# A change to a kernel

A Trainium2 kernel in raw Bass for eight cores. Each change is traced through the code before it is run; then its result is given, and at the end why.

## The inputs

From the reference program:

~~~python
kernel_name = 'mk_seq_postln_d1_jaxref_1024_f8151c'
def setup_inputs(seed: int = 0):
    np.random.seed(seed)
    _w = jnp.asarray
    def _L0_attn_setup():
        import jax, jax.numpy as jnp
        import numpy as np
        B, T = (4, 2048)
        D_MODEL = 1024
        N_HEADS = 8
        HEAD_DIM = 256
        KV_LRANK = 64
        def _orthogonalize_per_head(w):
            chunks = w.reshape(N_HEADS, HEAD_DIM, D_MODEL)
            def ns(m):
                A = m @ m.T
                Bm = 1.5 * jnp.eye(HEAD_DIM, dtype=m.dtype) - 0.5 * A
                return Bm @ m
            return jax.vmap(ns)(chunks).reshape(w.shape)
        key = jax.random.key(seed)
        ks = jax.random.split(key, 6)
        def lin(k, out_dim, in_dim):
            bound = 1.0 / np.sqrt(in_dim)
            return jax.random.uniform(k, (out_dim, in_dim), jnp.float32, -bound, bound)
        Wq = _orthogonalize_per_head(lin(ks[0], N_HEADS * HEAD_DIM, D_MODEL))
        return {'x': jax.random.normal(ks[1], (B, T, D_MODEL), jnp.float32), 'Wq': Wq, 'Wkv_down': lin(ks[2], KV_LRANK, D_MODEL), 'Wk_up': lin(ks[3], N_HEADS * HEAD_DIM, KV_LRANK), 'Wv_up': lin(ks[4], N_HEADS * HEAD_DIM, KV_LRANK), 'Wo': lin(ks[5], D_MODEL, N_HEADS * HEAD_DIM)}
    _L0_attn_in = _L0_attn_setup()
    def _L0_ffn_setup():
        import jax, jax.numpy as jnp
        import numpy as np
        LORA_DIM = 16
        LORA_TOKEN_INDEX = 1
        B, S, D, H = (4, 2048, 1024, 4096)
        key = jax.random.key(seed)
        ks = jax.random.split(key, 6)
        x = jax.random.normal(ks[0], (B, S, D), dtype=jnp.float32)
        W1 = jax.random.normal(ks[1], (H, D), dtype=jnp.float32) * 0.02
        b1 = jnp.zeros((H,), dtype=jnp.float32)
        W2 = jax.random.normal(ks[2], (D, H), dtype=jnp.float32) * 0.02
        b2 = jnp.zeros((D,), dtype=jnp.float32)
        scale = jnp.asarray(0.001, dtype=jnp.float32)
        return {'x': x, 'W1': W1, 'b1': b1, 'W2': W2, 'b2': b2, 'scale': scale}
    _L0_ffn_in = _L0_ffn_setup()
    _d = {
        "L0_attn_x": _L0_attn_in["x"],
        "L0_attn_Wq": _L0_attn_in["Wq"],
        "L0_attn_Wkv_down": _L0_attn_in["Wkv_down"],
        "L0_attn_Wk_up": _L0_attn_in["Wk_up"],
        "L0_attn_Wv_up": _L0_attn_in["Wv_up"],
        "L0_attn_Wo": _L0_attn_in["Wo"],
        "L0_ffn_W1": _L0_ffn_in["W1"],
        "L0_ffn_b1": _L0_ffn_in["b1"],
        "L0_ffn_W2": _L0_ffn_in["W2"],
        "L0_ffn_b2": _L0_ffn_in["b2"],
        "L0_ffn_scale": _L0_ffn_in["scale"],
    }
    _x0 = _d["L0_attn_x"]
    _d["L0_attn_x"] = jax.random.normal(jax.random.fold_in(jax.random.key(seed), 1), (8, 2048, 1024), dtype=_x0.dtype)
    del _x0
    return _d
~~~

## The kernel

This version passes the check below. Parts that the changes do not touch are left out, as marked.

~~~python
import numpy as np
import concourse.bass as bass
import concourse.mybir as mybir
from concourse.bass_utils import run_bass_kernel_spmd
F32 = mybir.dt.float32
F32R = mybir.dt.float32r
BF16 = mybir.dt.bfloat16
AF = mybir.ActivationFunctionType
ALU = mybir.AluOpType
AX = mybir.AxisListType
D, T, H, LR, FF = 1024, 2048, 8, 64, 4096
DC = D // 128
QBS = 512
NQB = T // QBS
KC = T // 128
HCN = FF // 128
LN_EPS = 1e-5
U_CLAMP = 80.0
AL = 64.0
NU = 256
NM = 2 * HCN
NT = 32
HS = 5
def ge(e, sem, v):
    if v > 0:
        e.wait_ge(sem, v)
def u_on_act(n):
    return n % 8 in (0, 2, 3, 5, 6)
N_ACT_U = [sum(u_on_act(i) for i in range(n + 1)) for n in range(NU)]
N_DVE_U = [sum(not u_on_act(i) for i in range(n + 1)) for n in range(NU)]
# ... lines 31 to 33 left out
def build_nc():
    nc = bass.Bass("TRN2", target_bir_lowering=False, detect_race_conditions=False)
    def din(name, shape):
        return nc.dram_tensor(name, shape, F32, kind="ExternalInput").ap()
# ... lines 38 to 49 left out
    out = nc.dram_tensor("out", [T, D], F32, kind="ExternalOutput").ap()
    z1d = nc.dram_tensor("z1d", [T, D], F32, kind="Internal").ap()
    evd = nc.dram_tensor("evd", [4, 4, 256], F32, kind="Internal").ap()
    base = 16640
    def at(name, shape, dt, off):
        return nc.alloc_sbuf_tensor_at(name, shape, dt, offset=base + off)
# ... lines 56 to 62 left out
    mv = at("mv", [128, 8, 2], F32, 2816)
    rsd = at("rsd", [128, 8], F32, 2880)
    lnv = at("lnv", [128, 8], F32, 2912)
    sclc = at("sclc", [128, 1], F32, 2944)
    kmx = at("kmx", [128, 4], F32, 2976)
# ... lines 68 to 70 left out
    QS = at("QS", [128, NQB, H, QBS], F32R, 3584)
    WQ = at("WQ", [128, 2, 4, D], F32, 3584)
    AT = at("AT", [128, 4, D], F32, 36352)
    WKU = at("WKU", [128, 16, 128], F32, 52736)
    ZM = at("ZM", [128, 2, DC, 2, 512], F32R, 3584)
    KST = at("KST", [128, T], F32R, 69120)
    KVT = at("KVT", [128, KC, 2, 192], F32R, 77312)
    AM = at("AM", [128, 2, DC, 512], F32R, 101888)
    XM = at("XM", [128, 12, 2, 512], F32R, 134656)
    XR = at("XR", [128, 4, 2, 512], F32, 183808)
    KVS = at("KVS", [64, 2, 512], F32, 200192)
    WKV = at("WKV", [128, DC, LR], F32, 204288)
    WKM = at("WKM", [128, 2, DC, LR], F32R, 206336)
    SQK = at("SQK", [128, 2, 512], BF16, 200192)
    SQ = at("SQ", [128, 2, 512], BF16, 210432)
    KTD = at("KTD", [128, 512], F32, 134656)
    ET = at("ET", [128, 4, 1024], F32, 101888)
    EV = at("EV", [128, 4, 1024], F32R, 101888)
    EU = at("EU", [128, 3, 1024], F32R, 118272)
    DT = at("DT", [128, 512], F32, 130560)
    U32 = at("U32", [128, 512], F32, 132608)
    UM = at("UM", [128, 4, 2, 512], F32R, 134656)
    BT = at("BT", [128, 4, 2, D], F32R, 151040)
    XT = at("XT", [128, 4, D], F32, 183808)
    WO = at("WO", [128, 4, D], F32, 183808)
    ZS0 = at("ZS0", [128, 4, D], F32, 183808)
    WVU = at("WVU", [128, 16, 128], F32, 200192)
    HM = at("HM", [128, HS, 2, 1024], F32R, 69120)
# ... lines 99 to 104 left out
    ACC = at("ACC", [128, 8, D], F32, 151040)
    S = [nc.alloc_psum_tensor("S0", [128, 1024], F32), nc.alloc_psum_tensor("S1", [128, 1024], F32)]
    P4 = [nc.alloc_psum_tensor(f"P{i}", [128, 512], F32) for i in range(4)]
    PU = P4[0:3]
    PY = P4[3]
    def sem(name):
        return nc.alloc_semaphore(name)
# ... lines 112 to 131 left out
    a_exp, a_eu, a_den, a_ua, a_btu, a_rs = (sem("a_exp"), sem("a_eu"), sem("a_den"), sem("a_ua"), sem("a_btu"),
                                            sem("a_rs"))
    a_za, a_gelu, a_ha, a_w1u, a_w2u, a_r2 = (sem("a_za"), sem("a_gelu"), sem("a_ha"), sem("a_w1u"), sem("a_w2u"),
                                             sem("a_r2"))
    v_wk, v_av, v_xq, v_kst, v_km, v_qq, v_qm, v_kt, v_nb = (sem("v_wk"), sem("v_av"), sem("v_xq"), sem("v_kst"),
                                                          sem("v_km"), sem("v_qq"), sem("v_qm"), sem("v_kt"),
                                                          sem("v_nb"))
    v_eu, v_ev, v_rc, v_u32, v_uq, v_btv, v_r1, v_st, v_z, v_zc = (
        sem("v_eu"), sem("v_ev"), sem("v_rc"), sem("v_u32"), sem("v_uq"), sem("v_btv"), sem("v_r1"), sem("v_st"),
        sem("v_z"), sem("v_zc"))
    v_zq, v_w1f, v_w1v, v_w2f, v_w2v, v_hq, v_add, v_s2, v_n2 = (
        sem("v_zq"), sem("v_w1f"), sem("v_w1v"), sem("v_w2f"), sem("v_w2v"), sem("v_hq"), sem("v_add"),
        sem("v_s2"), sem("v_n2"))
    g_c, g_idn = sem("g_c"), sem("g_idn")
    def f(ap):
        return ap.bitcast(F32)
    def xslot(tb, c):
        return (tb * DC + c) % 12
    def z_out(tq, cp, m):
        h, r = tq // 2, (tq % 2) * 256
        return ZM[:, h, 2 * cp:2 * cp + 2, m, r:r + 256]
    def pv_head(n):
        return n // 8
    def hd(i):
        return PU[i % 3]
    def sync_program(e):
        e.dma_start(out=WKU[:], in_=wku).then_inc(s_c0, 16)
        e.dma_start(out=WKV[:], in_=wkv).then_inc(s_c0, 16)
        def load_wq(p):
            for j in range(4):
                e.dma_start(out=WQ[:, p % 2, j, :], in_=wq[p, :, j, :]).then_inc(s_wq[p % 2], 16)
        def load_x(k):
            tb, j = divmod(k, 4)
            ge(e, v_xq, 2 * (k - 4) + 2)
            e.dma_start(out=XR[:, k % 4, :, :], in_=xT[tb, :, 2 * j:2 * j + 2, :]).then_inc(s_x[k % 4], 16)
# ... lines 167 to 182 left out
        for p in range(4):
            if p == 0:
                e.wait_ge(v_xq, 32)
            else:
                e.wait_ge(pe_bt, 2 * p)
            for j in range(4):
                e.dma_start(out=WO[:, j, :], in_=wo[p, :, j, :]).then_inc(s_wo, 16)
        def load_xt(qi):
            for t in range(4):
                r = (qi * 4 + t) * 128
                e.dma_start(out=XT[:, t, :], in_=xtok[r:r + 128, :]).then_inc(s_xt, 16)
# ... lines 194 to 197 left out
        load_xt(1)
        def load_w1(m):
            hc = m % HCN
            s = m % 2
            if m == 0:
                e.wait_ge(pe_bt, 8)
                e.wait_ge(s_zst, 64)
            elif m == 1:
                e.wait_ge(pe_pv, 255)
            else:
                e.wait_ge(v_w1v, m - 1)
            e.dma_start(out=W1R[s][:], in_=w1[hc]).then_inc(s_w1[s], 16)
            tok = 1 + 2 * (hc // 8)
            src = z1d[tok:tok + 1, (hc % 8) * 128:(hc % 8 + 1) * 128]
            e.dma_start(out=e1b[:, s, :], in_=bass.AP(tensor=src.tensor, offset=src.offset,
                                                      ap=[[0, 128], [1, 128]])).then_inc(s_w1[s], 16)
        def load_w2(tau):
            g, half = divmod(tau % 16, 2)
            for k in range(4):
                if tau == 0:
                    if k == 0:
                        e.wait_ge(pe_pv, NU)
                else:
                    e.wait_ge(v_w2v, 4 * (tau - 1) + k + 1)
                e.dma_start(out=W2R[:, k, :], in_=w2[g, half, :, k, :]).then_inc(s_w2[k], 16)
        def load_e2(tau):
            g, half = divmod(tau % 16, 2)
            if tau < 2:
                e.wait_ge(v_uq, 16)
            else:
                e.wait_ge(v_w2f, 8 * (tau - 1))
            if tau == 0:
                e.wait_ge(s_evd, 256)
            for ii in range(2):
                src = evd[2 * half + ii, g // 2, :]
                e.dma_start(out=E2[:, tau % 2, ii * 256:(ii + 1) * 256],
                            in_=bass.AP(tensor=src.tensor, offset=src.offset,
                                        ap=[[0, 128], [1, 256]])).then_inc(s_e2[tau % 2], 16)
        load_w1(0)
        e.wait_ge(s_zst, 128)
        load_xt(2)
        e.wait_ge(s_zst, 192)
        for t in range(8):
            if t >= 4:
                e.wait_ge(pe_zb, 4 * (t // 2 - 1))
            e.dma_start(out=ZS0[:, t % 4, :], in_=z1d[t * 128:(t + 1) * 128, :]).then_inc(s_zs0[(t // 2) % 2], 16)
        load_w1(1)
        load_w2(0)
        e.wait_ge(pe_zb, 16)
        load_xt(3)
        load_e2(0)
        load_w1(2)
        load_e2(1)
        load_w1(3)
        load_w2(1)
        load_w1(4)
        for G in range(16):
            if G == 7:
                load_w1(33)
                load_w2(16)
                load_e2(16)
                load_w2(17)
                load_e2(17)
                load_w1(34)
                load_w1(35)
                load_w1(36)
                continue
            if G == 15:
                break
            load_w1(4 * G + 5)
            load_w1(4 * G + 6)
            load_w2(2 * G + 2)
            load_e2(2 * G + 2)
            load_w2(2 * G + 3)
            load_e2(2 * G + 3)
            load_w1(4 * G + 7)
            if G < 14:
                load_w1(4 * G + 8)
        for t in range(8):
            e.wait_ge(s_out[t], 32)
        e.nop()
    def tensor_program(e):
        def at_pair(p):
            e.wait_ge(s_wq[p % 2], 64 * (p // 2 + 1))
            if p == 0:
                e.wait_ge(s_c0, 32)
            ge(e, a_at, p - 1)
            for half in range(2):
                for j in range(4):
                    mm = e.matmul(S[p % 2][:, half * 512:(half + 1) * 512], WKU[:, 4 * p + j, :],
                                  WQ[:, p % 2, j, half * 512:(half + 1) * 512], start=(j == 0), stop=(j == 3))
            mm.then_inc(pe_at)
        def tr_pair(p):
            e.wait_ge(a_at, p + 1)
            if p == 0:
                e.wait_ge(g_idn, 2)
            for half in range(2):
                b = 2 * p + half
                ge(e, v_av, b - 1)
                for j in range(4):
                    c = 4 * half + j
                    mm = e.transpose(PU[b % 2][:, j * 128:(j + 1) * 128], AT[:, p, c * 128:(c + 1) * 128], idn[:])
                mm.then_inc(pe_tr)
        def kv(tb):
            if tb == 0:
                e.wait_ge(v_wk, 1)
                e.wait_ge(a_wk, 1)
            ge(e, v_kst, tb)
            ge(e, a_sqk, tb)
            ge(e, a_kvs, tb)
            for c in range(DC):
                s = xslot(tb, c)
                e.wait_ge(a_xa, tb * DC + c + 1)
                e.wait_ge(v_xq, tb * DC + c + 1)
                e.matmul(PY[0:64, :], WKM[:, 0, c, :], XM[:, s, 0, :], start=(c == 0), stop=False)
                mm = e.matmul(PY[0:64, :], WKM[:, 1, c, :], XM[:, s, 1, :], start=False, stop=(c == DC - 1))
            mm.then_inc(pe_kv)
        def kn_kt(tb):
            e.wait_ge(a_sqk, tb + 1)
            if tb == 0:
                e.wait_ge(g_c, 6)
            ge(e, v_km, tb)
            e.matmul(PU[2][:], masks[64:128, 1, :], SQK[64:128, tb % 2, :], start=True, stop=True).then_inc(pe_kn)
            e.wait_ge(a_kvs, tb + 1)
            for j in range(4):
                mm = e.transpose(S[1][:, tb * 256 + j * 64:tb * 256 + (j + 1) * 64],
                                 KVS[:, tb % 2, j * 128:(j + 1) * 128], idn[0:64, 0:64])
            mm.then_inc(pe_kt)
        def q(tb, p):
            n = 4 * tb + p
            if n < 2:
                e.wait_ge(v_av, 8)
            else:
                e.wait_ge(v_qq, 2 * (n - 1))
                e.wait_ge(a_sqq, n - 1)
# ... lines 333 to 339 left out
        def qn(n):
            e.wait_ge(a_sqq, n + 1)
            ge(e, v_qm, n)
            e.matmul(S[0][:, 0:512], masks[:, 0, :], SQ[:, n % 2, :], start=True, stop=True)
            e.matmul(S[0][:, 512:1024], masks[:, 1, :], SQ[:, n % 2, :], start=True, stop=True).then_inc(pe_qn)
# ... lines 345 to 378 left out
        def weighted(n):
            hi, kk = pv_head(n), n % 8
            o = 64 if hi % 2 == 0 else 0
            e.wait_ge(v_ev, n + 1)
            if u_on_act(n):
                e.wait_ge(a_eu, N_ACT_U[n])
            if n == 0:
                e.wait_ge(g_c, 6)
                e.wait_ge(v_kt, 4)
                e.wait_ge(a_kt, 2)
            if kk == 0 and hi >= 3:
                e.wait_ge(v_u32, 2 * ((hi - 3) // 2 + 1))
            for j in range(2):
# ... lines 392 to 397 left out
        def bt_half(p, half):
            i = 2 * p + half
            e.wait_ge(s_wo, 64 * (p + 1))
            if i == 0:
                e.wait_ge(s_wvu, 16)
            ge(e, v_btv, i)
            for j in range(4):
                mm = e.matmul(PY[:], WVU[:, 4 * p + j, :], WO[:, j, half * 512:(half + 1) * 512],
                              start=(j == 0), stop=(j == 3))
            mm.then_inc(pe_bt)
# ... lines 408 to 426 left out
        def z1_cols():
            e.wait_ge(v_z, 1)
            e.wait_ge(v_r1, 8)
            for c in range(DC):
                mm = e.transpose(PY[:, c * 32:(c + 1) * 32], XT[0:32, 0, c * 128:(c + 1) * 128], idn[0:32, 0:32])
            mm.then_inc(pe_z1)
        def zb(b, j):
            i = 16 * b + j
            if b == 0:
# ... lines 436 to 443 left out
                src = [ZS0[:, (2 * tq) % 4, :], ZS0[:, (2 * tq + 1) % 4, :]]
            else:
                tq, cp = ZB1[j]
                bank = S[(j // 2) % 2][:, (j % 2) * 512:(j % 2 + 1) * 512]
                if j < 4:
                    e.wait_ge(v_hq, HCN)
                    e.wait_ge(a_ha, HCN)
                else:
                    e.wait_ge(v_zq, i - 3)
                if cp == 0:
# ... lines 454 to 461 left out
        def ffn1(m):
# ... lines 463 to 471 left out
            for c in range(DC):
                for k in range(2):
                    for half in range(2):
                        mm = e.matmul(ps[:, half * 512:(half + 1) * 512], W1M[m % 2][:, k, c, :],
                                      ZM[:, half, c, k, :], start=(c == 0 and k == 0),
                                      stop=(c == DC - 1 and k == 1))
            mm.then_inc(pe_F)
        def ffn2(tau, t):
            i = 8 * tau + t
            G = tau // 2
# ... lines 482 to 486 left out
            if i < 4:
                e.wait_ge(v_r1, 32)
                e.wait_ge(v_u32, 32)
            else:
                e.wait_ge(v_add, i - 3)
            ps = P4[i % 4]
# ... lines 493 to 501 left out
        for n in range(NU + 1):
# ... lines 503 to 505 left out
            if n >= 1:
                weighted(n - 1)
            if qi == 0 and u >= 10 and (u - 10) % 12 in (0, 2) and u < 50:
                bt_half((u - 10) // 12, ((u - 10) % 12) // 2)
            if 1 <= qi <= 3 and 8 <= u <= 22 and u % 2 == 0:
                y_half(qi - 1, (u - 8) // 2)
            if qi == 1 and u == 32:
                z1_cols()
            if qi == 3 and 36 <= u <= 58 and u % 2 == 0:
                zb(0, (u - 36) // 2)
        for j in range(12, 16):
# ... lines 517 to 523 left out
        for G in range(16):
            if G not in (7, 15):
                ffn1(4 * G + 4)
            for t in range(8):
                ffn2(2 * G, t)
                if G == 7 and t in (0, 1, 4, 5):
                    j = 4 * (t // 4) + 2 * (t % 4)
                    zb(1, j)
                    zb(1, j + 1)
            for t in range(8):
                ffn2(2 * G + 1, t)
                if G == 7 and t in (0, 1, 4, 5):
                    j = 8 + 4 * (t // 4) + 2 * (t % 4)
                    zb(1, j)
# ... lines 538 to 544 left out
    def vector_program(e):
        def stt_q(o, a, x):
            return e.scalar_tensor_tensor(o, f(a), -(AL - 1.0), x, op0=ALU.mult, op1=ALU.add)
        def stt_v(o, w, u):
            return e.scalar_tensor_tensor(o, w, AL, f(u), op0=ALU.mult, op1=ALU.subtract)
        def av(b):
            p, half = divmod(b, 2)
            e.wait_ge(a_au, b + 1)
            cs = slice(4 * half, 4 * half + 4)
            pc = slice(p * 128, (p + 1) * 128)
            stt_v(AM[:, 1, cs, pc], PU[b % 2][:].rearrange("p (a b) -> p a b", a=4),
                  AM[:, 0, cs, pc]).then_inc(v_av)
        def xq(tb, c):
            i = tb * DC + c
            e.wait_ge(a_xa, i + 1)
            s = xslot(tb, c)
            stt_q(XM[:, s, 1, :], XM[:, s, 0, :], XR[:, (i // 2) % 4, i % 2, :]).then_inc(v_xq)
        def kst_v(tb):
            e.wait_ge(a_sqk, tb + 1)
            ts = slice(tb * 512, (tb + 1) * 512)
            stt_v(KST[64:128, ts], PY[0:64, :], KST[0:64, ts]).then_inc(v_kst)
        def km(tb):
            e.wait_ge(pe_kn, tb + 1)
            e.reduce_max(kmx[:, tb:tb + 1], PU[2][:], axis=AX.X).then_inc(v_km)
        def kt(i):
            e.wait_ge(a_kt, i + 1)
            src = S[1][:, i * 512:(i + 1) * 512].rearrange("p (a b) -> p a b", a=8)
            ka = KVT[:, 8 * i:8 * i + 8, 0, 64:128]
            td = KTD[:].rearrange("p (a b) -> p a b", a=8)
            if i == 0:
                e.wait_ge(pe_q, 16)
            ge(e, v_kt, 2 * i)
            e.tensor_sub(td, src, f(ka)).then_inc(v_kt)
            e.wait_ge(v_kt, 2 * i + 1)
            e.scalar_tensor_tensor(KVT[:, 8 * i:8 * i + 8, 1, 64:128], td, AL - 1.0, src,
                                   op0=ALU.mult, op1=ALU.add).then_inc(v_kt)
        def q_evac(n):
            tb, p = divmod(n, 4)
            e.wait_ge(a_sqq, n + 1)
            stt_q(QS[64:128, tb, 2 * p, :], QS[0:64, tb, 2 * p, :], PU[n % 2][0:64, :]).then_inc(v_qq)
            stt_q(QS[64:128, tb, 2 * p + 1, :], QS[0:64, tb, 2 * p + 1, :], PU[n % 2][64:128, :]).then_inc(v_qq)
        def qm(n):
            tb, p = divmod(n, 4)
            e.wait_ge(pe_qn, n + 1)
            e.reduce_max(qmx[:, 8 * tb + 2 * p:8 * tb + 2 * p + 2],
                         S[0][:].rearrange("p (a b) -> p a b", a=2), axis=AX.X).then_inc(v_qm)
# ... lines 591 to 599 left out
        for tb in range(NQB):
            kst_v(tb)
            for p in range(4):
                n = 4 * tb + p
                q_evac(n)
                if tb < 3 and p in (1, 3):
                    for c in range(4 if p == 3 else 0, 8 if p == 3 else 4):
                        xq(tb + 1, c)
                if p == 0:
# ... lines 609 to 621 left out
        def unit(n):
            x = ET[:, n % 4, :]
            if not u_on_act(n):
                e.wait_ge(a_exp, n + 1)
                ge(e, pe_pv, n - 2)
                e.tensor_scalar_mul(EU[:, n % 3, :], x, (AL - 1.0) / AL).then_inc(v_eu)
                e.wait_ge(v_eu, N_DVE_U[n])
            else:
                e.wait_ge(a_eu, N_ACT_U[n])
            e.tensor_sub(EV[:, n % 4, :], x, f(EU[:, n % 3, :])).then_inc(v_ev)
        def recip(P, k):
            if k == 0:
                e.wait_ge(a_den, 2 * P + 2)
            cs = slice(k * 128, (k + 1) * 128)
            e.reciprocal(DT[:, cs], DT[:, cs]).then_inc(v_rc)
        def u32(P):
            e.wait_ge(v_rc, 4 * P + 4)
            ge(e, a_ua, P)
            ge(e, v_uq, P)
            for h in range(2):
                ps = slice(h * 64, h * 64 + 64)
                e.tensor_mul(U32[ps, :], hd(2 * P + h)[ps, :], DT[ps, :]).then_inc(v_u32)
        def uq(P):
            e.wait_ge(a_ua, P + 1)
            stt_q(UM[:, P % 4, 1, :], UM[:, P % 4, 0, :], U32[:]).then_inc(v_uq)
        def epilogue(P, k):
            if 2 <= k <= 5:
                recip(P, k - 2)
            if k == 5:
                u32(P)
            if k == (8 if P % 4 == 0 else 6):
                uq(P)
        def btv(i):
            p, half = divmod(i, 2)
            e.wait_ge(a_btu, i + 1)
            hs = slice(half * 512, (half + 1) * 512)
            stt_v(BT[:, p, 1, hs], PY[:], BT[:, p, 0, hs]).then_inc(v_btv)
        def r1(qi, j):
            t, half = divmod(j, 2)
            i = 8 * qi + j
            hs = slice(half * 512, (half + 1) * 512)
            e.wait_ge(pe_y, i + 1)
            e.wait_ge(s_xt, 64 * (qi + 1))
            e.tensor_add(XT[:, t, hs], PY[:], XT[:, t, hs]).then_inc(v_r1)
            e.wait_ge(v_r1, i + 1)
            e.bn_stats(bst[:, t, half, :], XT[:, t, hs]).then_inc(v_st)
            if half == 1:
                e.wait_ge(v_st, 13 * qi + 3 * t + 2)
                e.bn_aggr(mv[:, t, :], bst[:, t, :, :]).then_inc(v_st)
        def var_eps(qi):
            e.wait_ge(v_st, 13 * qi + 12)
            e.tensor_scalar_add(rsd[:, 0:4], mv[:, 0:4, 1], LN_EPS).then_inc(v_st)
        def z_norm(qi, t):
            e.wait_ge(a_rs, 2 * (qi + 1))
            e.tensor_scalar(XT[:, t, :], XT[:, t, :], mv[:, t, 0:1], lnv[:, t:t + 1],
                            op0=ALU.subtract, op1=ALU.mult).then_inc(v_z)
        def z_cols():
            e.wait_ge(pe_z1, 1)
            e.wait_ge(s_c1, 32)
            e.tensor_scalar(oddc[:], PY[:, 0:256].rearrange("p (c t) -> p c t", c=8)[:, :, 2:18:2],
                            sclc[:], None, op0=ALU.mult).then_inc(v_zc)
        def zq(i):
            b, j = divmod(i, 16)
            tq, cp = (ZB0 if b == 0 else ZB1)[j]
            bank = PY[:] if b == 0 else S[(j // 2) % 2][:, (j % 2) * 512:(j % 2 + 1) * 512]
            e.wait_ge(a_za, i + 1)
            stt_q(z_out(tq, cp, 1), z_out(tq, cp, 0), bank.rearrange("p (a b) -> p a b", a=2)).then_inc(v_zq)
        def w1_fold(m):
            hc, s = m % HCN, m % 2
            e.wait_ge(s_w1[s], 32 * (m // 2 + 1))
            if m == 0:
                e.wait_ge(v_zc, 1)
            for c in range(DC):
                fold = e.scalar_tensor_tensor(W1R[s][:, c, :], e1b[:, s, :],
                                              oddc[:, c, hc // 8:hc // 8 + 1], W1R[s][:, c, :],
                                              op0=ALU.mult, op1=ALU.add)
            fold.then_inc(v_w1f)
        def w1_v(m):
            s = m % 2
            e.wait_ge(a_w1u, m + 1)
            stt_v(W1M[s][:, 1, :, :], W1R[s][:], W1M[s][:, 0, :, :]).then_inc(v_w1v)
        def w2_fold(tau, k):
            g, half = divmod(tau % 16, 2)
            hc = 4 * g + k
            e.wait_ge(s_w2[k], 16 * (tau + 1))
            if k == 0:
                e.wait_ge(s_e2[tau % 2], 32 * (tau // 2 + 1))
            for ii in range(2):
                cs = slice(ii * 256, (ii + 1) * 256)
                j = 4 + 2 * half + ii
                e.scalar_tensor_tensor(W2R[:, k, cs], E2[:, tau % 2, cs], oddc[:, hc % 8, j:j + 1],
                                       W2R[:, k, cs], op0=ALU.mult, op1=ALU.add).then_inc(v_w2f)
        def w2_v(tau, k):
            e.wait_ge(a_w2u, 4 * tau + k + 1)
            stt_v(W2M[tau % 2][:, k, 1, :], W2R[:, k, :], W2M[tau % 2][:, k, 0, :]).then_inc(v_w2v)
        def w2_prep(tau):
            w2_fold(tau, 0)
            w2_fold(tau, 1)
            w2_v(tau, 0)
            w2_fold(tau, 2)
            w2_v(tau, 1)
            w2_fold(tau, 3)
            w2_v(tau, 2)
            w2_v(tau, 3)
        def hq(m):
            s = m % HS
            e.wait_ge(a_ha, m + 1)
            stt_q(HM[:, s, 1, :], HM[:, s, 0, :], S[m % 2][:]).then_inc(v_hq)
        def add(tau, t):
            i = 8 * tau + t
            b, half = tau // 16, tau % 2
            hs = slice(half * 512, (half + 1) * 512)
            e.wait_ge(pe_t, i + 1)
            if tau % 16 < 2 and half == 0:
                e.wait_ge(s_b2[t], 16 * (b + 1))
            e.tensor_add(ACC[:, t, hs], P4[i % 4][:], ACC[:, t, hs]).then_inc(v_add)
        def stats2(b, t):
            e.wait_ge(v_add, 8 * (16 * b + 15) + t + 1)
            for half in range(2):
                e.bn_stats(bst[:, t, half, :], ACC[:, t, half * 512:(half + 1) * 512]).then_inc(v_s2)
            e.wait_ge(v_s2, 32 * b + 4 * t + 2)
            e.bn_aggr(mv[:, t, :], bst[:, t, :, :]).then_inc(v_s2)
            e.wait_ge(v_s2, 32 * b + 4 * t + 3)
            e.tensor_scalar_add(rsd[:, t:t + 1], mv[:, t, 1:2], LN_EPS).then_inc(v_s2)
        def norm2(b, t):
            e.wait_ge(a_r2, 2 if b == 0 else 2 + 2 * (t + 1))
            e.tensor_scalar(ACC[:, t, :], ACC[:, t, :], mv[:, t, 0:1], lnv[:, t:t + 1],
                            op0=ALU.subtract, op1=ALU.mult).then_inc(v_n2)
        e.wait_ge(v_nb, 3)
        for n in range(NU):
            qi, u = divmod(n, 64)
            unit(n)
            if n >= 16:
                epilogue(n // 16 - 1, n % 16)
            if qi == 0 and u >= 11 and (u - 11) % 12 in (0, 2) and u < 51:
                btv(2 * ((u - 11) // 12) + ((u - 11) % 12) // 2)
            if qi >= 1 and 9 <= u <= 23 and u % 2 == 1:
                r1(qi - 1, (u - 9) // 2)
            if qi >= 1 and u == 24:
                var_eps(qi - 1)
            if qi >= 1 and 27 <= u <= 30:
                z_norm(qi - 1, u - 27)
            if qi == 1 and u == 33:
                z_cols()
            if qi == 3 and u == 31:
                w1_fold(0)
            if qi == 3 and u == 33:
                w1_v(0)
            if qi == 3 and 37 <= u <= 59 and u % 2 == 1:
                zq((u - 37) // 2)
        for i in range(12, 16):
            zq(i)
        for k in range(2, 6):
            epilogue(15, k)
        w1_fold(1)
        epilogue(15, 6)
        w1_v(1)
        hq(0)
        w1_fold(2)
        for j in range(2):
            r1(3, j)
        w1_v(2)
        for j in range(2, 5):
            r1(3, j)
        hq(1)
        w1_fold(3)
        for j in range(5, 8):
            r1(3, j)
        w1_v(3)
        var_eps(3)
        w2_prep(0)
        for t in range(4):
            z_norm(3, t)
        hq(2)
        w1_fold(4)
        w2_fold(1, 0)
        w1_v(4)
        w2_fold(1, 1)
        w2_v(1, 0)
        w2_fold(1, 2)
        w2_v(1, 1)
        w2_fold(1, 3)
        w2_v(1, 2)
        w2_v(1, 3)
        for G in range(16):
            b = G // 8
            hq(4 * G + 3)
            last = G % 8 == 7
            for t in range(8):
                add(2 * G, t)
                if not last:
                    if t == 0:
                        hq(4 * G + 4)
                    if t == 1:
                        w1_fold(4 * G + 5)
                    if t == 2:
                        w1_v(4 * G + 5)
                    if t == 4:
                        w1_fold(4 * G + 6)
                    if t == 5:
                        w1_v(4 * G + 6)
                elif G == 7:
                    if t in (1, 2, 5, 6):
                        j = 4 * (t // 4) + 2 * ((t - 1) % 4)
                        zq(16 + j)
                        zq(16 + j + 1)
                    if t == 3:
                        w1_fold(33)
                    if t == 4:
                        w1_v(33)
            for t in range(8):
                add(2 * G + 1, t)
                if not last:
                    if t == 0:
                        w2_fold(2 * G + 2, 0)
                    if t == 1:
                        w2_fold(2 * G + 2, 1)
                        w2_v(2 * G + 2, 0)
                    if t == 3:
                        w2_fold(2 * G + 2, 2)
                        w2_v(2 * G + 2, 1)
                    if t == 5:
                        w2_fold(2 * G + 2, 3)
                        w2_v(2 * G + 2, 2)
                    if t == 7:
                        w2_v(2 * G + 2, 3)
                elif G == 7:
                    stats2(0, t)
                    if t in (1, 2, 5, 6):
                        j = 8 + 4 * (t // 4) + 2 * ((t - 1) % 4)
                        zq(16 + j)
                        zq(16 + j + 1)
                else:
                    stats2(1, t)
                    if t >= 1:
                        norm2(1, t - 1)
            if G == 7:
                w2_prep(16)
                for t in range(8):
                    norm2(0, t)
                w2_prep(17)
                hq(32)
                w1_fold(34)
                w1_v(34)
                hq(33)
                w1_fold(35)
                w1_v(35)
                hq(34)
                w1_fold(36)
                w1_v(36)
            elif G < 15:
                w2_prep(2 * G + 3)
                hq(4 * G + 5)
                w1_fold(4 * G + 7)
                w1_v(4 * G + 7)
                hq(4 * G + 6)
                if G < 14:
                    w1_fold(4 * G + 8)
                    w1_v(4 * G + 8)
        norm2(1, 7)
    def scalar_program(e):
        def scaled(o, x, s):
            return e.activation(out=o, in_=x, func=AF.Copy, scale=s)
        def at_copy(p):
            e.wait_ge(pe_at, p + 1)
            scaled(AT[:, p, :], S[p % 2][:], 1.0 / 16.0).then_inc(a_at)
        def au(b):
            p, half = divmod(b, 2)
            e.wait_ge(pe_tr, b + 1)
            scaled(AM[:, 0, 4 * half:4 * half + 4, p * 128:(p + 1) * 128],
                   PU[b % 2][:].rearrange("p (a b) -> p a b", a=4), AL - 1.0).then_inc(a_au)
        def xa(tb, c):
            i = tb * DC + c
            k = i // 2
            if i % 2 == 0:
                e.wait_ge(s_x[k % 4], 16 * (k // 4 + 1))
            if i >= 12:
                ptb = (i - 12) // DC
                e.wait_ge(pe_q, 4 * (ptb + 1))
            scaled(XM[:, xslot(tb, c), 0, :], XR[:, k % 4, i % 2, :], 1.0 / AL).then_inc(a_xa)
        def kv_evac(tb):
            e.wait_ge(pe_kv, tb + 1)
            scaled(KST[0:64, tb * 512:(tb + 1) * 512], PY[0:64, :], AL - 1.0).then_inc(a_kst)
            ge(e, pe_kt, tb - 1)
            scaled(KVS[:, tb % 2, :], PY[0:64, :], 1.0).then_inc(a_kvs)
            ge(e, pe_kn, tb - 1)
            e.activation(out=SQK[64:128, tb % 2, :], in_=PY[0:64, :], func=AF.Square).then_inc(a_sqk)
        def q_evac(n):
            tb, p = divmod(n, 4)
            e.wait_ge(pe_q, n + 1)
            if n == 0:
                e.wait_ge(pe_tr, 8)
            scaled(QS[0:64, tb, 2 * p, :], PU[n % 2][0:64, :], 1.0 / AL).then_inc(a_qa)
            scaled(QS[0:64, tb, 2 * p + 1, :], PU[n % 2][64:128, :], 1.0 / AL).then_inc(a_qa)
            ge(e, pe_qn, n - 1)
            e.activation(out=SQ[:, n % 2, :], in_=PU[n % 2][:], func=AF.Square).then_inc(a_sqq)
        def kt_a(i):
            e.wait_ge(pe_kt, 2 * i + 2)
            if i == 0:
                e.wait_ge(g_c, 6)
            scaled(KVT[:, 8 * i:8 * i + 8, 0, 64:128],
                   S[1][:, i * 512:(i + 1) * 512].rearrange("p (a b) -> p a b", a=8), 1.0).then_inc(a_kt)
        e.wait_ge(s_c0, 32)
        scaled(WKM[:, 0, :, :], WKV[:], AL - 1.0).then_inc(a_wk)
        at_copy(0)
# ... lines 927 to 937 left out
        for tb in range(NQB):
            kv_evac(tb)
            for p in range(4):
                q_evac(4 * tb + p)
                if tb < 3 and p in (1, 3):
                    for c in range(4 if p == 3 else 0, 8 if p == 3 else 4):
                        xa(tb + 1, c)
        kt_a(0)
        kt_a(1)
        def exp(n):
            qi, h = n // 64, (n // 8) % 8
            e.wait_ge(pe_S, n + 1)
            ge(e, pe_pv, n - 3)
            if n == 0:
                e.wait_ge(v_nb, 3)
            e.activation(out=ET[:, n % 4, :], in_=S[n % 2][:], func=AF.Exp,
                         bias=nbias[:, 8 * qi + h:8 * qi + h + 1], scale=1.0).then_inc(a_exp)
        def eu(n):
            e.wait_ge(a_exp, n + 1)
            ge(e, pe_pv, n - 2)
            scaled(EU[:, n % 3, :], ET[:, n % 4, :], (AL - 1.0) / AL).then_inc(a_eu)
        def den(P, h):
            ge(e, v_u32, 2 * P)
            e.wait_ge(pe_pv, 16 * P + 8 * (h + 1))
            src = hd(2 * P + h)[64:128, :] if h == 0 else hd(2 * P + h)[0:64, :]
            scaled(DT[h * 64:h * 64 + 64, :], src, 1.0).then_inc(a_den)
        def ua(P):
            e.wait_ge(v_u32, 2 * P + 2)
            ge(e, pe_y, 8 * (P // 4))
            scaled(UM[:, P % 4, 0, :], U32[:], 1.0 / AL).then_inc(a_ua)
        def btu(i):
            p, half = divmod(i, 2)
            e.wait_ge(pe_bt, i + 1)
            scaled(BT[:, p, 0, half * 512:(half + 1) * 512], PY[:], AL - 1.0).then_inc(a_btu)
        def rstd(qi):
            e.wait_ge(v_st, 13 * qi + 13)
            e.activation(out=rsd[:, 4:8], in_=rsd[:, 0:4], func=AF.Ln).then_inc(a_rs)
            e.wait_ge(a_rs, 2 * qi + 1)
            ge(e, v_z, 4 * qi)
            e.activation(out=lnv[:, 0:4], in_=rsd[:, 4:8], func=AF.Exp, scale=-0.5).then_inc(a_rs)
        def za(i):
            b, j = divmod(i, 16)
            tq, cp = (ZB0 if b == 0 else ZB1)[j]
            bank = PY[:] if b == 0 else S[(j // 2) % 2][:, (j % 2) * 512:(j % 2 + 1) * 512]
            e.wait_ge(pe_zb, i + 1)
            if i == 0:
                e.wait_ge(pe_S, 192)
            if i == 12:
                e.wait_ge(pe_S, NU)
            if i == 16:
                e.wait_ge(pe_F, HCN)
            scaled(z_out(tq, cp, 0), bank.rearrange("p (a b) -> p a b", a=2), 1.0 / AL).then_inc(a_za)
        def gelu_h(m):
            b, hc, s = m // HCN, m % HCN, m % HS
            ps = S[m % 2]
            e.wait_ge(pe_F, m + 1)
            e.activation(out=ps[:], in_=ps[:], func=AF.Gelu, bias=b1s[:, hc:hc + 1]).then_inc(a_gelu)
            e.wait_ge(a_gelu, m + 1)
            if m >= HS:
                e.wait_ge(pe_t, 16 * ((m - HS) // 4 + 1))
            if m == 32:
                e.wait_ge(pe_zb, 32)
            scaled(HM[:, s, 0, :], ps[:], 1.0 / AL).then_inc(a_ha)
        def w1_u(m):
            s = m % 2
            e.wait_ge(v_w1f, m + 1)
            if m == 1:
                e.wait_ge(pe_pv, NU)
            ge(e, pe_F, m - 1)
            scaled(W1M[s][:, 0, :, :], W1R[s][:], AL - 1.0).then_inc(a_w1u)
        def w2_u(tau, k):
            e.wait_ge(v_w2f, 8 * tau + 2 * k + 2)
            if tau == 0:
                e.wait_ge(pe_y, 32)
            elif tau == 1:
                e.wait_ge(s_zst, 256)
            else:
                e.wait_ge(pe_t, 8 * (tau - 1))
            scaled(W2M[tau % 2][:, k, 0, :], W2R[:, k, :], AL - 1.0).then_inc(a_w2u)
        exp(0)
        for n in range(NU):
            qi, u = divmod(n, 64)
            if n + 1 < NU:
                exp(n + 1)
            if u_on_act(n):
                eu(n)
            P, k = n // 16, n % 16
            if k == 10:
                den(P, 0)
            if P >= 1 and k == 1:
                den(P - 1, 1)
            if P >= 1 and k == (8 if (P - 1) % 4 == 0 else 6):
                ua(P - 1)
            if qi == 0 and u >= 11 and (u - 11) % 12 in (0, 2) and u < 51:
                btu(2 * ((u - 11) // 12) + ((u - 11) % 12) // 2)
            if qi >= 1 and u == 25:
                rstd(qi - 1)
            if qi == 3 and u == 32:
                w1_u(0)
            if qi == 3 and 37 <= u <= 59 and u % 2 == 1:
                za((u - 37) // 2)
        for i in range(12, 16):
            za(i)
        den(15, 1)
        w1_u(1)
        ua(15)
        gelu_h(0)
        w1_u(2)
        gelu_h(1)
        w1_u(3)
        rstd(3)
        for k in range(4):
            w2_u(0, k)
        gelu_h(2)
        w1_u(4)
        for k in range(4):
            w2_u(1, k)
        for G in range(16):
            gelu_h(4 * G + 3)
            last = G % 8 == 7
            if not last:
                gelu_h(4 * G + 4)
                w1_u(4 * G + 5)
                w1_u(4 * G + 6)
                for k in range(4):
                    w2_u(2 * G + 2, k)
                for k in range(4):
                    w2_u(2 * G + 3, k)
                gelu_h(4 * G + 5)
                w1_u(4 * G + 7)
                gelu_h(4 * G + 6)
                if G < 14:
                    w1_u(4 * G + 8)
            elif G == 7:
                for i in range(16, 20):
                    za(i)
                w1_u(33)
                for i in range(20, 32):
                    za(i)
                for k in range(4):
                    w2_u(16, k)
                e.wait_ge(v_s2, 32)
                e.activation(out=lnv[:], in_=rsd[:], func=AF.Ln).then_inc(a_r2)
                e.wait_ge(a_r2, 1)
                e.activation(out=lnv[:], in_=lnv[:], func=AF.Exp, scale=-0.5).then_inc(a_r2)
                for k in range(4):
                    w2_u(17, k)
                gelu_h(32)
                w1_u(34)
                gelu_h(33)
                w1_u(35)
                gelu_h(34)
                w1_u(36)
            else:
                for t in range(8):
                    e.wait_ge(v_s2, 32 + 4 * t + 4)
                    e.activation(out=lnv[:, t:t + 1], in_=rsd[:, t:t + 1], func=AF.Ln).then_inc(a_r2)
                    e.wait_ge(a_r2, 2 + 2 * t + 1)
                    e.activation(out=lnv[:, t:t + 1], in_=lnv[:, t:t + 1], func=AF.Exp, scale=-0.5).then_inc(a_r2)
    def gpsimd_program(e):
        kt3 = f(KVT[:]).rearrange("p a b c -> p (a b) c")
        e.memset(idn[:], 0.0).then_inc(g_idn)
        e.wait_ge(g_idn, 1)
        e.affine_select(out=idn[:], in_=idn[:], compare_op=ALU.not_equal, fill=1.0, base=0,
                        pattern=[[-1, 128]], channel_multiplier=1).then_inc(g_idn)
        e.wait_ge(g_idn, 2)
        e.memset(masks[0:64, 0, :], 1.0).then_inc(g_c)
        e.wait_ge(g_c, 1)
        e.memset(masks[64:128, 0, :], 0.0).then_inc(g_c)
        e.wait_ge(g_c, 2)
        e.memset(masks[0:64, 1, :], 0.0).then_inc(g_c)
        e.wait_ge(g_c, 3)
        e.memset(masks[64:128, 1, :], 1.0).then_inc(g_c)
        e.wait_ge(g_c, 4)
        e.memset(kt3[:, :, 0:64], 1.0).then_inc(g_c)
        e.wait_ge(g_c, 5)
        e.memset(kt3[:, :, 128:192], 1.0).then_inc(g_c)
        for qi in range(NQB):
            for t in range(4):
                e.wait_ge(v_z, 4 * qi + t + 1)
                r = (qi * 4 + t) * 128
                e.dma_start(out=z1d[r:r + 128, :], in_=XT[:, t, :]).then_inc(s_zst, 16)
            if qi == 0:
                e.wait_ge(s_zst, 64)
                for i in range(4):
                    for r in range(4):
                        src = z1d[9 + 2 * i:10 + 2 * i, r:D:4]
                        e.dma_start(out=evd[i, r:r + 1, :], in_=src,
                                    allow_slow_non_contiguous=True).then_inc(s_evd, 16)
        def load_acc(b):
            for t in range(8):
                r = (8 * b + t) * 128
                if b == 1:
                    e.wait_ge(s_out[t], 16)
                e.dma_start(out=ACC[:, t, :], in_=z1d[r:r + 128, :]).then_inc(s_acc, 16)
            for t in range(8):
                e.wait_ge(s_acc, 16 * (8 * b + 8))
                e.dma_start(out=ACC[:, t, :], in_=bass.AP(tensor=b2r.tensor, offset=b2r.offset,
                                                         ap=[[0, 128], [1, D]]),
                            accum_op=ALU.add).then_inc(s_b2[t], 16)
        def store_out(b):
            for t in range(8):
                e.wait_ge(v_n2, 8 * b + t + 1)
                r = (8 * b + t) * 128
                e.dma_start(out=out[r:r + 128, :], in_=ACC[:, t, :]).then_inc(s_out[t], 16)
        e.wait_ge(pe_y, 32)
        load_acc(0)
        for tq in range(4):
            if tq == 0:
                e.wait_ge(pe_t, 14 * 8)
            else:
                e.wait_ge(pe_zb, 16 + 4 * tq)
            for tt in range(2):
                r = (8 + 2 * tq + tt) * 128
                e.dma_start(out=ZS1[:, tt, :], in_=z1d[r:r + 128, :]).then_inc(s_zs1, 16)
        store_out(0)
        load_acc(1)
        store_out(1)
# ... lines 1156 to 1162 left out
_NC_CACHE = None
def kernel(L0_attn_x, L0_attn_Wq, L0_attn_Wkv_down, L0_attn_Wk_up, L0_attn_Wv_up,
           L0_attn_Wo, L0_ffn_W1, L0_ffn_b1, L0_ffn_W2, L0_ffn_b2, L0_ffn_scale):
    global _NC_CACHE
    def arr(a):
        return np.asarray(a, dtype=np.float32)
    def padded(wu):
        o = np.zeros((128, 16, 128), np.float32)
        w = arr(wu).reshape(16, 128, LR)
        for fc in range(16):
            k = ((fc // 2) % 2) * 64
            o[:, fc, k:k + 64] = w[fc]
        return o
    x = arr(L0_attn_x)
    B = x.shape[0]
# ... lines 1178 to 1189 left out
    if _NC_CACHE is None:
        _NC_CACHE = build_nc()
# ... lines 1192 to 1199 left out
~~~

## The check

Each version is built for the chip and then run in the instruction-level simulator with its race detector on. The run must end, and the outputs must be finite and agree with the reference within bounds. A version can fail by a data race, a semaphore race, a deadlock, NaN or inf, wrong values, a read of memory that it has not written, or a refusal by the build. The simulator fills memory that was never written with NaN and refuses most reads of bytes that still belong to an earlier tile. The race detector takes semaphore waits and drains, with what follows from them, as order. Queue order serves between TensorE's matmuls and transposes, except in the row-tile case below; on another engine it does not order a compute instruction's write after an earlier compute instruction's read, whatever the distance. It also counts as data races, when nothing orders them, two engines on one PSUM bank and 32-partition quadrant, reads included; two matmuls from different row tiles of one tiling mode into one bank and quadrant; and two Pool instructions in which different Q7 cores both read or both write the same 16 partitions, the cores being counted from each operand's start partition. A wait on an engine's compute instruction covers its earlier compute instructions. Most reads of SBUF or PSUM bytes last written under another tensor's name are refused, padding included.

## Change 1, to the kernel above

~~~diff
--- before.py
+++ after.py
@@ -246,33 +246,28 @@
         e.wait_ge(pe_zb, 16)
         load_xt(3)
         load_e2(0)
+        load_e2(1)
         load_w1(2)
-        load_e2(1)
         load_w1(3)
         load_w2(1)
         load_w1(4)
-        for G in range(16):
+        load_w1(5)
+        load_e2(2)
+        load_w2(2)
+        load_w1(6)
+        for G in range(15):
+            load_w1(4 * G + 7)
+            if G < 14 and G != 7:
+                load_w1(4 * G + 8)
+            load_e2(2 * G + 3)
+            load_w2(2 * G + 3)
             if G == 7:
-                load_w1(33)
-                load_w2(16)
-                load_e2(16)
-                load_w2(17)
-                load_e2(17)
-                load_w1(34)
-                load_w1(35)
-                load_w1(36)
-                continue
-            if G == 15:
-                break
-            load_w1(4 * G + 5)
-            load_w1(4 * G + 6)
-            load_w2(2 * G + 2)
-            load_e2(2 * G + 2)
-            load_w2(2 * G + 3)
-            load_e2(2 * G + 3)
-            load_w1(4 * G + 7)
+                load_w1(4 * G + 8)
             if G < 14:
-                load_w1(4 * G + 8)
+                load_e2(2 * G + 4)
+                load_w2(2 * G + 4)
+                load_w1(4 * G + 9)
+                load_w1(4 * G + 10)
         for t in range(8):
             e.wait_ge(s_out[t], 32)
         e.nop()
@@ -803,81 +798,72 @@
         w2_fold(1, 3)
         w2_v(1, 2)
         w2_v(1, 3)
+        w1_fold(5)
         for G in range(16):
-            b = G // 8
+            last = G == 15
+            turn = G == 7
+            if not last:
+                w1_v(4 * G + 5)
             hq(4 * G + 3)
-            last = G % 8 == 7
+            if not last:
+                w1_fold(4 * G + 6)
+            if not last and not turn:
+                w1_v(4 * G + 6)
+                hq(4 * G + 4)
             for t in range(8):
                 add(2 * G, t)
-                if not last:
-                    if t == 0:
-                        hq(4 * G + 4)
-                    if t == 1:
-                        w1_fold(4 * G + 5)
-                    if t == 2:
-                        w1_v(4 * G + 5)
-                    if t == 4:
-                        w1_fold(4 * G + 6)
-                    if t == 5:
-                        w1_v(4 * G + 6)
-                elif G == 7:
-                    if t in (1, 2, 5, 6):
-                        j = 4 * (t // 4) + 2 * ((t - 1) % 4)
-                        zq(16 + j)
-                        zq(16 + j + 1)
-                    if t == 3:
-                        w1_fold(33)
-                    if t == 4:
-                        w1_v(33)
+                if last:
+                    continue
+                if turn and t in (1, 2, 5, 6):
+                    j = 4 * (t // 4) + 2 * ((t - 1) % 4)
+                    zq(16 + j)
+                    zq(16 + j + 1)
+                if t == 1 and not turn:
+                    w1_fold(4 * G + 7)
+                if t in (3, 4, 5, 6):
+                    w2_fold(2 * G + 2, t - 3)
             for t in range(8):
                 add(2 * G + 1, t)
-                if not last:
-                    if t == 0:
-                        w2_fold(2 * G + 2, 0)
-                    if t == 1:
-                        w2_fold(2 * G + 2, 1)
-                        w2_v(2 * G + 2, 0)
-                    if t == 3:
-                        w2_fold(2 * G + 2, 2)
-                        w2_v(2 * G + 2, 1)
-                    if t == 5:
-                        w2_fold(2 * G + 2, 3)
-                        w2_v(2 * G + 2, 2)
-                    if t == 7:
-                        w2_v(2 * G + 2, 3)
-                elif G == 7:
+                if last:
+                    stats2(1, t)
+                    if t >= 1:
+                        norm2(1, t - 1)
+                    continue
+                if t < 4:
+                    w2_v(2 * G + 2, t)
+                if turn:
                     stats2(0, t)
                     if t in (1, 2, 5, 6):
                         j = 8 + 4 * (t // 4) + 2 * ((t - 1) % 4)
                         zq(16 + j)
                         zq(16 + j + 1)
-                else:
-                    stats2(1, t)
-                    if t >= 1:
-                        norm2(1, t - 1)
-            if G == 7:
-                w2_prep(16)
+                elif t == 4 and G < 14:
+                    w1_fold(4 * G + 8)
+                if not turn and t >= 5:
+                    w2_fold(2 * G + 3, t - 5)
+            if last:
+                continue
+            if turn:
                 for t in range(8):
                     norm2(0, t)
-                w2_prep(17)
-                hq(32)
-                w1_fold(34)
-                w1_v(34)
-                hq(33)
-                w1_fold(35)
-                w1_v(35)
-                hq(34)
-                w1_fold(36)
-                w1_v(36)
-            elif G < 15:
-                w2_prep(2 * G + 3)
-                hq(4 * G + 5)
+                for k in range(3):
+                    w2_fold(2 * G + 3, k)
+            w2_fold(2 * G + 3, 3)
+            for k in range(4):
+                w2_v(2 * G + 3, k)
+            if turn:
+                w1_v(4 * G + 6)
+                hq(4 * G + 4)
                 w1_fold(4 * G + 7)
-                w1_v(4 * G + 7)
-                hq(4 * G + 6)
-                if G < 14:
-                    w1_fold(4 * G + 8)
-                    w1_v(4 * G + 8)
+            w1_v(4 * G + 7)
+            hq(4 * G + 5)
+            if turn:
+                w1_fold(4 * G + 8)
+            if G < 14:
+                w1_v(4 * G + 8)
+            hq(4 * G + 6)
+            if G < 14:
+                w1_fold(4 * G + 9)
         norm2(1, 7)
     def scalar_program(e):
         def scaled(o, x, s):
@@ -1053,47 +1039,50 @@
         for k in range(4):
             w2_u(1, k)
         for G in range(16):
+            last = G == 15
+            turn = G == 7
+            if not last:
+                w1_u(4 * G + 5)
             gelu_h(4 * G + 3)
-            last = G % 8 == 7
-            if not last:
-                gelu_h(4 * G + 4)
-                w1_u(4 * G + 5)
-                w1_u(4 * G + 6)
-                for k in range(4):
-                    w2_u(2 * G + 2, k)
-                for k in range(4):
-                    w2_u(2 * G + 3, k)
-                gelu_h(4 * G + 5)
-                w1_u(4 * G + 7)
-                gelu_h(4 * G + 6)
-                if G < 14:
-                    w1_u(4 * G + 8)
-            elif G == 7:
-                for i in range(16, 20):
-                    za(i)
-                w1_u(33)
-                for i in range(20, 32):
-                    za(i)
-                for k in range(4):
-                    w2_u(16, k)
-                e.wait_ge(v_s2, 32)
-                e.activation(out=lnv[:], in_=rsd[:], func=AF.Ln).then_inc(a_r2)
-                e.wait_ge(a_r2, 1)
-                e.activation(out=lnv[:], in_=lnv[:], func=AF.Exp, scale=-0.5).then_inc(a_r2)
-                for k in range(4):
-                    w2_u(17, k)
-                gelu_h(32)
-                w1_u(34)
-                gelu_h(33)
-                w1_u(35)
-                gelu_h(34)
-                w1_u(36)
-            else:
+            if last:
                 for t in range(8):
                     e.wait_ge(v_s2, 32 + 4 * t + 4)
                     e.activation(out=lnv[:, t:t + 1], in_=rsd[:, t:t + 1], func=AF.Ln).then_inc(a_r2)
                     e.wait_ge(a_r2, 2 + 2 * t + 1)
                     e.activation(out=lnv[:, t:t + 1], in_=lnv[:, t:t + 1], func=AF.Exp, scale=-0.5).then_inc(a_r2)
+                continue
+            if not turn:
+                w1_u(4 * G + 6)
+                gelu_h(4 * G + 4)
+            else:
+                for i in range(16, 24):
+                    za(i)
+            if turn:
+                w2_u(2 * G + 2, 0)
+                w2_u(2 * G + 2, 1)
+                for i in range(24, 28):
+                    za(i)
+                w2_u(2 * G + 2, 2)
+                w2_u(2 * G + 2, 3)
+                for i in range(28, 32):
+                    za(i)
+                e.wait_ge(v_s2, 32)
+                e.activation(out=lnv[:], in_=rsd[:], func=AF.Ln).then_inc(a_r2)
+                e.wait_ge(a_r2, 1)
+                e.activation(out=lnv[:], in_=lnv[:], func=AF.Exp, scale=-0.5).then_inc(a_r2)
+            else:
+                for k in range(4):
+                    w2_u(2 * G + 2, k)
+            for k in range(4):
+                w2_u(2 * G + 3, k)
+            if turn:
+                w1_u(4 * G + 6)
+                gelu_h(4 * G + 4)
+            w1_u(4 * G + 7)
+            gelu_h(4 * G + 5)
+            if G < 14:
+                w1_u(4 * G + 8)
+            gelu_h(4 * G + 6)
     def gpsimd_program(e):
         kt3 = f(KVT[:]).rearrange("p a b c -> p (a b) c")
         e.memset(idn[:], 0.0).then_inc(g_idn)
~~~

### Trace

1. The diff hunk by hunk.
 - Sync: reorders the loads of W1R/e1b (s_w1), W2R (s_w2) and E2 (s_e2). `load_e2(1)` precedes `load_w1(2)`, the prologue goes on to w1(5), e2(2), w2(2), w1(6), and the loop covers G=0..14.
 - Vector: adds `w1_fold(5)` before the loop and reorders w1_fold, w1_v, w2_fold, w2_v, hq, zq and norm2 around the adds. Semaphores: v_w1f, v_w1v, v_w2f, v_w2v, v_hq, v_zq, v_n2.
 - Scalar: reorders w1_u, gelu_h, w2_u and za. Buffers: W1M, HM, W2M, ZM and PSUM S.
 No tensor, space or operand shape changes. TensorE and Pool programs are untouched. The waits inside the helpers stay.

2. Is every index still issued once and in order, since all counts are cumulative?
 - Sync w1: 0..6, then G=0 gives 7,8,9,10 and G=6 gives 31,32,33,34. G=7 gives 35, then 36 after w2(17), then 37,38. G=13 gives 59..62 and G=14 gives 63.
 - Sync w2/e2: 0,1,2, then 2G+3 and 2G+4, with 31 last at G=14.
 - Vector folds: 5 before the loop, then 4G+6, 4G+7, 4G+8 and 4G+9. At G=7, 34 is at the head, then 35,36,37. G=14 ends with 62,63.
 - w1_v runs 5,6,7,8 in G=0, 33..36 in G=7 and 61..63 in G=14; w1_u matches.
 - hq is 4G+3..4G+6, with 63 alone at G=15; gelu_h matches.
 - w2_fold and w2_v cover 2..31 in (tau,k) order.
 Each sequence is complete and monotone.

3. Can the sync queue block Vector in the prologue? `load_e2(0)` and `load_e2(1)` both wait `v_uq` 16, reached by `epilogue(15, 6)`, which precedes `w1_v(1)`. Vector before it needs only w1(0) and w1(1), already queued. E2(0)'s `s_evd` wait precedes e2(1) on the queue. Next, w1(2) needs v_w1v 1, w1(3) needs 2, w2(1) needs v_w2v 1..4 (w2_prep(0)), and w1(4) needs v_w1v 3. `w1_fold(4)` comes after w2_prep(0), so it is served. w1(5) needs v_w1v 4, and w1_v(3) is earlier. No cycle there.

4. Trip G=0, Vector's head. `w1_v(5)` waits a_w1u 6. Scalar's `w1_u(5)` waits v_w1f 6 (the new pre-loop fold) and `pe_F` 4.
 ffn1's waits are partly left out. The S[1] reuse needs hq(1), and W1M[1] needs w1_v(3); both are earlier on Vector. Then gelu_h(3) and hq(3) run.
 `w1_fold(6)` needs load 6, behind e2(2) (v_w2f 8) and w2(2) (v_w2v 5..8), all incremented before the loop; v_w1v 5 is w1_v(4).
 `w1_v(6)` needs w1_u(6) with pe_F 5. The printed tensor loop has `ffn1(4 * G + 4)` ahead of ffn2(0,0), so no add is needed first. hq(4) before add(0,0) likewise needs only pe_F 5.

5. Trip G=0, the adds. w1_fold(7) needs v_w1v 6, given at the head. w2_fold(2,0..3) at t=3..6 uses loads already queued.
 In tau 1, w2_v(2,0) needs w2_u(2,0) with `pe_t` 8; ffn2 tau 0 is done by then. w1_fold(8) at t=4 needs v_w1v 7, which is w1_v(6).
 At t=5, w2_fold(3,0) needs load_w2(3,0), with v_w2v 9 from t=0; queued before it are w1(8) and e2(3), the latter needing v_w2f 16. All reached.
 Scalar's w2_u(3) waits pe_t 16. ffn2 i=15 needs `v_add` 12, and Vector waits for w2_u(3) only after all 16 adds. It closes.

6. Tail of G=0. w1_v(7) needs pe_F 6, with ffn1(5) needing S[1] from hq(3) and W1M 5. w1_v(8) needs pe_F 7: ffn1(6), with hq(4) and w1_v(6) issued. hq(5) and hq(6) follow.
 w1_fold(9) needs load 9 behind e2(4) (v_w2f 24, tau 2) and w2(4) (v_w2v 13..16, tau 3). Both precede it, and v_w1v 8 was just given. The next trip's w1_fold(10) has v_w1v 9.

7. Can an early load or fold overwrite a live slot? `e.wait_ge(v_w1v, m - 1)` means w1_v(m-2) is done, which itself waited for w1_u(m-2); fold(m-2) precedes both, so W1R and e1b are free. E2: `8 * (tau - 1)` covers folds through tau-2. W2R[:, k] waits w2_v(tau-1,k). A completion count also cannot mix two loads on one semaphore: each next load follows the consumer that waited for the previous full count. The Trainium skill's warning, on the DMA page, that two in-flight DMAs may mix counts is met, since the two s_w1 DMAs of one load are waited for together at 32.

8. Does the early gelu_h(4G+4) overwrite an HM slot? For m=8, slot 3 last held m=3; the wait is pe_t 16, the end of G=0. For m=9, slot 4 held m=4; the wait is 32, and gelu 9 runs after G=1's adds. At the head of G the required count 16G is already reachable, as all earlier adds are done.

9. W1M and W2M: w1_u(m) waits pe_F m-1, so ffn1(m-2) has read its slot. w2_u(tau) waits pe_t 8(tau-1), so tau-2 is read. w1_v and w2_v follow through a_w1u and a_w2u.

10. The turn, G=7. w1_u(33) needs pe_F 32, and ffn1(31) follows hq(29) and w1_v(31). w1_fold(34) needs w1_v(32), done in G=6.
 Vector takes zq 16..23 in tau 14, while scalar takes za 16..23 first. At tau 15 t=2, w2_v(16,2) waits for w2_u(16,2), behind za 24..27. Is that circular? zb i=27 needs `v_zq` 24, which is zq(23), done in tau 14. ffn2(15,1) needs v_add 118, also done. So za 27 runs without zq 24..27.
 zb 28..31 need zq 24..27, taken at t=1,2, and ffn2(15,4) needs v_add 121. za 28..31 then serve zq at t=5,6. S banks rotate with period four, and each reuse waits through v_zq.

11. Turn's end. norm2(0) needs a_r2 2; scalar waits v_s2 32, all eight stats2. w2_fold(17) needs v_w2v 65..68, behind w1(35) (v_w1v 34, w1_v(33)) and e2(17) (v_w2f 128). Met.
 w1_v(34) needs pe_F 33; ffn1(32) needs ZM (zq 31) and w1_v(32). gelu_h(32) keeps `e.wait_ge(pe_zb, 32)`. The ZS1 address is left out; HM slot 2 still has no earlier write in G=7.
 w1_fold(36) needs v_w1v 35, and fold(37) needs e2(18) with v_w2f 136, w2(18) with v_w2v 72, and v_w1v 36. All precede.

12. End. G=14 takes w1_v(63), hq(61), hq(62). G=15 does hq(63), the adds, then stats2(1,t), with norm2(1,t-1) paired with scalar's per-t Ln/Exp as before. The removed `b` is not used in the loop; `add` has its own.

13. No fault found. The riskiest new order is w2_v(16,2) behind za 24..27 in the turn; `e.wait_ge(v_zq, i - 3)` asks only for zq 20..23 and closes it. What remains is the left-out waits of ffn1 and ffn2. The forecast is a pass.

Verdict before the run: it passes the check (chance of passing: 90 in 100).

### Result

The version passed the check. It also gave the right result on a Trainium2 chip.

## Why change 1 passed

A near version deadlocked:

~~~text
DeadlockException: Deadlock detected!
simulate(): machine quiescent with 5 timeline(s) still parked — deadlock:
  Core 0: DVE waits for SP, SP waits for DVE.
  Core 0: DVE is stuck at I-11531 (EventSemaphore, just before kernel.py:705): s_w2_0 (Sem126) is 272 and must be >= 288. SP I-507 (DMACopy, kernel.py:222) would add 16, but comes 7 instructions after I-500, where SP is stuck; 14 more instructions would add to it.
  Core 0: SP is stuck at I-500 (EventSemaphore, just before kernel.py:209): v_w1v (Sem199) is 34 and must be >= 35. DVE I-11553 (TensorScalarPtr, kernel.py:542) would add 1, but comes 22 instructions after I-11531, where DVE is stuck; 29 more instructions would add to it.
[cut]
~~~

From that version to this one:

~~~diff
--- before.py
+++ after.py
@@ -258,8 +258,10 @@
         for G in range(15):
             load_w1(4 * G + 7)
-            if G < 14:
+            if G < 14 and G != 7:
                 load_w1(4 * G + 8)
             load_e2(2 * G + 3)
             load_w2(2 * G + 3)
+            if G == 7:
+                load_w1(4 * G + 8)
             if G < 14:
                 load_e2(2 * G + 4)
~~~

The most breakable place is the turn, G == 7. There Vector issues `w2_fold(2 * G + 3, k)`, tau 17, before `w1_v(4 * G + 6)`, which is `w1_v(34)`. On the sync queue, `load_w1(36)` waits `e.wait_ge(v_w1v, m - 1)`, 35, and the 35th increment is `w1_v(34)`. So `load_w2(17)` must be issued before `load_w1(36)`.

The lines `if G < 14 and G != 7:` and the later `if G == 7:` do that. What then stands ahead of `load_w2(17)` needs v_w1v 34 (`w1_v(33)`, at the head of G = 7) and v_w2f 128 (the folds through tau 15). Its own waits are v_w2v 65 to 68, from `w2_v(16, k)`. All precede the tau 17 folds on Vector.

The near version issued `load_w1(36)` first. Its message fits: DVE waits for s_w2_0 at 288 = 16 * 18, holding 272, which is `w2_fold(17, 0)`. SP is stuck at I-500 on v_w1v 34 of 35, seven instructions ahead of I-507, the DMA that would supply the 16. DVE's increment, I-11553, lies behind I-11531. Each in-order queue holds what the other needs. The rule comes from the code's waits and the message.

The trace in hindsight. The forecast was right. Step 11 decided it, with step 2's "36 after w2(17)": the waits 65..68, 34 and 128 recount correctly, and `w1_fold(36)` follows `w1_v(34)`. Step 13 named another place as riskiest, the za order, while the near version broke in the load order.

Step 3 is false in "Vector before it needs only w1(0) and w1(1)": `r1(2, j)` also waits s_xt 192, served by `load_xt(2)`, which is queued before `load_w1(1)`; `z_cols` waits s_c1 32. Its conclusion stands. Step 4's "ffn1's waits are partly left out" is also inexact: none of ffn1's waits is printed.

Steps 4, 6, 10 and 11 rested partly on the left-out waits of ffn1 and ffn2, and step 11 on the left-out ZS1 address. The pass settles those doubts for the simulator, and the chip run gave the right result separately.

To carry over. When loads on one in-order queue are reordered together with their consumers, check at each special trip that no load waits for a consumer increment issued after another consumer that needs a later load on the same queue.
